# A change to a kernel

A Trainium2 kernel in raw Bass. Each change is traced through the code before it is run; then its result is given, and at the end why.

## The inputs

From the reference program:

~~~python
kernel_name = 'mk_seq_preln_d1_jaxref_r4_5c7816'
_drawn_inputs = setup_inputs
def setup_inputs(seed: int=0):
    np.random.seed(seed)
    _w = jnp.asarray
    def _L0_attn_setup():
        import jax, jax.numpy as jnp
        import numpy as np
        B, S, H = (2, 512, 512)
        NH, HD = (16, H // 16)
        WINDOW = 256
        THETA = 10000.0
        EPS = 1e-06
        def rmsnorm(x, w):
            var = jnp.mean(jnp.square(x), axis=-1, keepdims=True)
            return x * jax.lax.rsqrt(var + EPS) * w
        def rope(x, cos, sin):
            d2 = x.shape[-1] // 2
            x1, x2 = (x[..., :d2], x[..., d2:])
            c = cos[None, :, None, :]
            s = sin[None, :, None, :]
            return jnp.concatenate([x1 * c - x2 * s, x2 * c + x1 * s], axis=-1)
        key = jax.random.key(seed)
        k1, k2, k3 = jax.random.split(key, 3)
        sc = 1.0 / np.sqrt(H)
        return {'hidden_states': jax.random.normal(k1, (B, S, H), dtype=jnp.float32), 'Wqkv': jax.random.normal(k2, (H, 3 * H), dtype=jnp.float32) * sc, 'q_norm_w': jnp.ones((H,), dtype=jnp.float32), 'k_norm_w': jnp.ones((H,), dtype=jnp.float32), 'Wo': jax.random.normal(k3, (H, H), dtype=jnp.float32) * sc}
    _L0_attn_in = _L0_attn_setup()
    def _L0_ffn_setup():
        import jax, jax.numpy as jnp
        import numpy as np
        def ternary_quantize(t, threshold, scale):
            return jnp.where(t > threshold, scale, jnp.where(t < -threshold, -scale, 0.0)).astype(t.dtype)
        key = jax.random.key(seed)
        k1, k2, k3 = jax.random.split(key, 3)
        B, S, D = (4, 1024, 512)
        x = jax.random.normal(k1, (B, S, D), dtype=jnp.float32)
        weight = jax.random.normal(k2, (D, D), dtype=jnp.float32) * 0.02
        rram_variation = jax.random.normal(k3, (D, D), dtype=jnp.float32) * 0.05
        return {'x': x, 'weight': weight, 'rram_variation': rram_variation}
    _L0_ffn_in = _L0_ffn_setup()
    _d = {'L0_attn_hidden_states': _L0_attn_in['hidden_states'], 'L0_attn_Wqkv': _L0_attn_in['Wqkv'], 'L0_attn_q_norm_w': _L0_attn_in['q_norm_w'], 'L0_attn_k_norm_w': _L0_attn_in['k_norm_w'], 'L0_attn_Wo': _L0_attn_in['Wo'], 'L0_ffn_weight': _L0_ffn_in['weight'], 'L0_ffn_rram_variation': _L0_ffn_in['rram_variation']}
    _x0 = _d['L0_attn_hidden_states']
    _d['L0_attn_hidden_states'] = jax.random.normal(jax.random.fold_in(jax.random.key(seed), 1), (1, 2048, 512), dtype=_x0.dtype)
    del _x0
    return _d
def setup_inputs(seed=0):
    import zlib
    import numpy as np
    out = dict(_drawn_inputs(seed))
    spreads = {'L0_attn_q_norm_w': (1.0, 0.2), 'L0_attn_k_norm_w': (1.0, 0.2)}
    factors = {}
    for name, (base, spread) in spreads.items():
        noise = np.random.default_rng([zlib.crc32(name.encode()), seed]).standard_normal(out[name].shape)
        drawn = base * np.exp(spread * noise) if base else spread * noise
        out[name] = jnp.asarray(drawn.astype(out[name].dtype))
    for name, factor in factors.items():
        out[name] = (out[name] * factor).astype(out[name].dtype)
    return out
~~~

## The kernel

This version passes the check below. Parts that the changes do not touch are left out, as marked.

~~~python
from contextlib import ExitStack
import numpy as np
import concourse.bass as bass
from concourse import mybir
F32 = mybir.dt.float32
F32R = mybir.dt.float32r
BF16 = mybir.dt.bfloat16
U32 = mybir.dt.uint32
ALU = mybir.AluOpType
ACT = mybir.ActivationFunctionType
AX_X = mybir.AxisListType.X
P = 128
SEQ, DIM = 2048, 512
HEADS, HEAD_DIM = 16, 32
HALF = HEAD_DIM // 2
WINDOW = 256
TILES = SEQ // P
CHUNKS = DIM // P
GROUP = 512
GT = GROUP // P
GROUPS = SEQ // GROUP
PAIRS = TILES // 2
STEPS = HEADS * PAIRS
STACKED = 3 * HEAD_DIM
MAXROWS = 2
NSTACK = 3
ST_LAG = 10
PV_LAG = 11
# ... lines 29 to 36 left out
    def done(self, instruction):
        return instruction.then_inc(self.sem, 1)
    def wait(self, engine, i):
        if i >= 0:
            engine.wait_ge(self.sem, i + 1)
class Arrivals:
    def __init__(self, sem, parts=1):
        self.sem, self.parts = sem, parts
    def sent(self, instruction):
        return instruction.then_inc(self.sem, 16)
    def wait(self, engine, use):
        if use >= 0:
            engine.wait_ge(self.sem, 16 * self.parts * (use + 1))
def build(nc, x_d, wqkv_d, qkw_d, wo_d, wf_d, rram_d, cos_d, sin_d, ident_d, out_d):
    ctx = ExitStack()
    with ctx:
        def sb(name, shape, dt=F32):
            return ctx.enter_context(nc.sbuf_tensor(name, shape, dt))
        def steps(name):
            return Steps(ctx.enter_context(nc.semaphore(name)))
        def arrivals(name, parts=1):
            return Arrivals(ctx.enter_context(nc.semaphore(name)), parts)
        sum_scr = nc.dram_tensor("sum_scr", [2, HEADS, SEQ // 2], F32, kind="Internal").ap()
        rec_scr = nc.dram_tensor("rec_scr", [2, HEADS, SEQ // 2], F32, kind="Internal").ap()
        qk_scr = nc.dram_tensor("qk_scr", [2, HEADS, 3, HEAD_DIM, SEQ], F32, kind="Internal").ap()
# ... lines 62 to 64 left out
        wqk = region_w[:, 0:8192].rearrange("p (s k n) -> p s k n", s=2, k=CHUNKS)
# ... lines 66 to 72 left out
        region_t = sb("region_t", [P, 8192], F32R)
        x_t = [region_t[:, 4096 * i:4096 * (i + 1)].rearrange("p (s k t) -> p s k t", s=2, k=CHUNKS)
               for i in range(2)]
# ... lines 76 to 83 stand in the diff
        sqsum = region_o[:, 7168:8192].rearrange("p (i t) -> p i t", i=2)
        o_t = region_o[:, :].rearrange("p (c t) -> p c t", c=CHUNKS)
        v = sb("v", [P, TILES, DIM])
        region_m = sb("region_m", [P, 5120])
        x_in = region_m[:, 0:2048].rearrange("p (i n) -> p i n", i=GT)
# ... lines 89 to 91 left out
        o_stage = region_m[:, 3072:4096].rearrange("p (i t) -> p i t", i=2)
        x3 = region_m[:, 0:2048].rearrange("p (i n) -> p i n", i=4)
        x1 = region_m[:, 2048:4096].rearrange("p (i n) -> p i n", i=4)
        y3 = region_m[:, 4096:5120].rearrange("p (i n) -> p i n", i=2)
        normed = sb("normed", [P, 4, GROUP])
        out_stage = normed
# ... lines 98 to 103 stand in the diff
        ident = sb("ident", [P, P])
        ident_bf = sb("ident_bf", [P, P], BF16)
        ones = sb("ones", [P, P])
        mask = sb("mask", [P, 2, P])
        qkw = sb("qkw", [P, 8])
        ln_bias = sb("ln_bias", [P, 2])
        stats = sb("stats", [P, GT, 6])
        mean_var = sb("mean_var", [P, GT, 2])
        dev = sb("dev", [P, GT])
        rstd = sb("rstd", [P, GT])
        rms_dev = sb("rms_dev", [P, 2, GT])
        rms_rec = sb("rms_rec", [P, 2, GT])
# ... lines 116 to 121 left out
        below = stage_w[:, 0, 0:DIM].bitcast(BF16).rearrange("p (i n) -> p i n", i=2)
        xq = stage_w[:, 1, 0:DIM].bitcast(BF16).rearrange("p (i n) -> p i n", i=2)
        psum = ctx.enter_context(nc.psum_tensor("psum", [P, 8, 512], F32))
        BANK_XT, BANK_SUMS, BANK_PAIR, BANK_RMS = 0, 1, 2, 6
        BANK_ST, BANK_O = 4, 6
# ... lines 127 to 134 stand in the diff
        a_half = [arrivals(f"a_half{i}", 3) for i in range(4)]
        w_high, w_low = steps("w_high"), steps("w_low")
        bn, aggr, ln_dev, ln_rstd, xhat = (steps(n) for n in ("bn", "aggr", "ln_dev", "ln_rstd", "xhat"))
        xtr, xt_high, xt_low = steps("xtr"), steps("xt_high"), steps("xt_low")
        qk_mm, v_mm, v_out = steps("qk_mm"), steps("v_mm"), steps("v_out")
        roped, squared, rotated, sq_added = steps("roped"), steps("squared"), steps("rotated"), steps("sq_added")
        sq_mm, r_dev, r_rec, diag_s, rms_mm = (steps(n) for n in ("sq_mm", "r_dev", "r_rec", "diag_s", "rms_mm"))
        scaled, q_high, q_low, k_low = steps("scaled"), steps("q_high"), steps("q_low"), steps("k_low")
        a_stack = [[arrivals(f"a_stack{i}{half}", 3) for half in range(2)] for i in range(NSTACK)]
        a_ones = [arrivals(f"a_ones{i}") for i in range(NSTACK)]
        a_rows = [arrivals(f"a_rows{i}") for i in range(2)]
        a_stage = [arrivals(f"a_stage{i}", 3) for i in range(2)]
        a_sums, a_recs, a_bc = arrivals("a_sums"), arrivals("a_recs"), arrivals("a_bc", 4)
        a_wraw = [arrivals(f"a_wraw{i}") for i in range(2)]
        a_wraw2 = [arrivals(f"a_wraw2{i}", 2) for i in range(2)]
# ... lines 150 to 155 left out
        a_x3 = [arrivals(f"a_x3{i}") for i in range(4)]
        a_out = [arrivals(f"a_out{i}") for i in range(4)]
        o_high, o_low, wo_mm, x1_s = steps("o_high"), steps("o_low"), steps("wo_mm"), steps("x1_s")
# ... lines 159 to 165 left out
        def pair_free(engine, n):
# ... lines 167 to 169 left out
            if p < 4:
                roped.wait(engine, 4 * (4 * g + p) + 3)
# ... lines 172 to 182 stand in the diff
            return normed[:, n % 4, :].bitcast(F32R) if n < 8 * GROUPS - 4 else last_n[:, n % 4, :].bitcast(F32R)
        def buffer_free(engine, n):
            if n < 8 * GROUPS - 4:
                a_half[n % 4].wait(engine, n // 4 - 1)
        def low_wait(engine, n):
            if n in LOW_DVE:
                k_low.wait(engine, LOW_DVE.index(n))
# ... lines 190 to 195 left out
        LOW_DVE = [8 * GROUPS - 4, 8 * GROUPS - 3]
# ... lines 197 to 199 left out
        STAGED = {4 * c + 4 + PV_LAG: c for c in range(2 * HEADS)}
        after = {2 * c + half: 32 * c + 28 + PV_LAG + 6 * half for c in range(CHUNKS) for half in range(2)}
        LOAD_SUMS = {n + 2: u for u, n in after.items()}
        RECIP = {n + 5 + 2 * (u % 2): u for u, n in after.items()}
# ... lines 204 to 209 stand in the diff
        @block.sync
        def _(eng):
            def load_x(g):
                for i in range(GT):
                    a_x.sent(eng.dma_start(x_in[:, i, :], x_tiles[GT * g + i]))
            def load_wo(k):
                if k >= 2:
                    wo_low.wait(eng, k - 2)
                a_wraw[k % 2].sent(eng.dma_start(stage_w[:, k % 2, 0:DIM], wo_d[P * k:P * (k + 1), :]))
            def load_trig(g):
                cols = slice(GROUP * g, GROUP * (g + 1))
                a_trig[g % 2].sent(eng.dma_start(trig[:, g % 2, 0, :], cos_d[:, cols]))
                a_trig[g % 2].sent(eng.dma_start(trig[:, g % 2, 1, :], sin_d[:, cols]))
            def store_half(g, c):
                n = 8 * g + c
                qk, hg, half = c // 4, (c // 2) % 2, c % 2
                for s in range(3):
# ... lines 227 to 229 left out
                        low_wait(eng, n)
                    dst = qk_scr[qk, 8 * hg:8 * hg + 8, s, HALF * half:HALF * (half + 1),
# ... lines 232 to 244 stand in the diff
            a_zero.sent(eng.dma_start(ones_scr[MAXROWS:rest, :], rec_bc[0:rest - MAXROWS, :]))
            const_set.wait(eng, 3)
            a_zero.sent(eng.dma_start(ones_scr[0:MAXROWS, :].rearrange("r (b t) -> (r b) t", t=P),
# ... lines 248 to 256 stand in the diff
                if g:
                    for c in range(4, 8):
                        store_half(g - 1, c)
                if g + 2 < GROUPS:
                    xhat.wait(eng, GT * (g + 1) + 3)
                    load_x(g + 2)
                if g + 1 < GROUPS:
                    for c in range(4):
                        store_half(g, c)
            def load_stack(h, half):
                i = h % NSTACK
                cols = slice(half_from(h), SEQ) if half else slice(0, half_from(h))
# ... lines 269 to 271 left out
                else:
                    rows = P
                    a_zero.wait(eng, 0)
                    if i < 2:
                        qk_mm.wait(eng, 8 * GROUPS - 1)
                    else:
                        v_mm.wait(eng, TILES - 1)
                    if half == 0:
                        a_ones[i].sent(eng.dma_start(f32(k_stack[i][STACKED:P, :]), ones_scr))
                a_stack[i][half].sent(eng.dma_start(f32(q_stack[i][STACKED:rows, cols]),
# ... lines 282 to 285 left out
            for i in range(2):
                a_half[i].wait(eng, 2 * (GROUPS - 1) - 1)
# ... lines 288 to 290 left out
            for i in range(2):
                a_half[i].wait(eng, 2 * GROUPS - 1)
            load_stack(0, 1)
            load_stack(1, 0)
            def load_x3(t):
                if t >= 4:
                    x1_s.wait(eng, t - 4)
                a_x3[t % 4].sent(eng.dma_start(x3[:, t % 4, :], x_tiles[t]))
            for s in range(LAST):
                if s in M_TR:
# ... lines 301 to 303 left out
                    dst = q_stack[h % NSTACK][STACKED:STACKED + MAXROWS, 1024 * half:1024 * (half + 1)]
                    a_rows[c % 2].sent(eng.dma_start(f32(dst), f32(max_rows[:, c % 2, :])))
                if s == 6:
                    load_stack(1, 1)
                if s in (8, 12):
                    load_stack(2, (8, 12).index(s))
                if s in (7, 9, 11, 13):
                    store_half(GROUPS - 1, {7: 6, 9: 7, 11: 2, 13: 3}[s])
                if s == 20:
                    for i in range(2, 4):
                        a_half[i].wait(eng, 2 * GROUPS - 1)
# ... lines 315 to 318 left out
                if s in STAGED:
                    c = STAGED[s]
                    h, half = divmod(c, 2)
# ... lines 322 to 334 stand in the diff
                    a_recs.wait(eng, u)
                    o_done.wait(eng, 2 * (u - 2) + 1)
                    for h in range(4):
                        a_bc.sent(eng.dma_start(
                            rec_bc[HEAD_DIM * h:HEAD_DIM * (h + 1), 1024 * half:1024 * (half + 1)],
                            rec_scr[half, 4 * c + h:4 * c + h + 1, :].to_broadcast([HEAD_DIM, SEQ // 2])))
                if s in LOAD_SUMS:
                    u = LOAD_SUMS[s]
                    c, half = divmod(u, 2)
                    a_stage[half].wait(eng, 4 * c + 3)
                    recd.wait(eng, u - 2)
                    a_sums.sent(eng.dma_start(sums[:, u % 2, :], sum_scr[half, 4 * c:4 * c + 4, :].rearrange(
                        "h (i t) -> (h i) t", t=32)))
                if s in RECIP:
                    u = RECIP[s]
                    c, half = divmod(u, 2)
# ... lines 351 to 361 stand in the diff
                if s + 8 in TERN:
                    k = TERN.index(s + 8)
# ... lines 364 to 367 left out
                    a_wraw2[k % 2].sent(eng.dma_start(stage_w[:, k % 2, 0:DIM], wf_d[P * k:P * (k + 1), :]))
                    a_wraw2[k % 2].sent(eng.dma_start(stage_w[:, k % 2, DIM:2 * DIM], rram_d[P * k:P * (k + 1), :]))
            for t in range(TILES):
                if t + 4 < TILES:
                    load_x3(t + 4)
                if t >= 3:
                    out_s.wait(eng, t - 3)
                    a_out[(t - 3) % 4].sent(eng.dma_start(out_tiles[t - 3], out_stage[:, (t - 3) % 4, :]))
            for t in range(TILES - 3, TILES):
                out_s.wait(eng, t)
                a_out[t % 4].sent(eng.dma_start(out_tiles[t], out_stage[:, t % 4, :]))
            for i in range(4):
                a_out[i].wait(eng, TILES // 4 - 1)
        @block.tensor
        def _(eng):
# ... lines 383 to 411 stand in the diff
                if g == 0:
                    wv_high.wait(eng, CHUNKS - 1)
                    wv_low.wait(eng, CHUNKS - 1)
                j = 0
                for k in range(CHUNKS):
                    for a, b in SPLIT:
                        last = nc.tensor.matmul(psum[:, BANK_PAIR + 2 * (n % 2) + e, :],
                                                x_t[g % 2][:, b, k, P * i:P * (i + 1)],
                                                wv[:, a, k, :], start=(j == 0), stop=(j == 11))
                        j += 1
                v_mm.done(last)
            def sum_squares(g, s):
                sq_added.wait(eng, 6 * g + 3 * s + 2)
                r_dev.wait(eng, 2 * g + s - 1)
                for i in range(GT):
                    last = nc.tensor.matmul(psum[:, BANK_SUMS, i:i + 1], sqsum[:, s, P * i:P * (i + 1)],
                                            ones[:, 0:1], start=True, stop=True)
                sq_mm.done(last)
            def spread_rms(g, s):
                diag_s.wait(eng, GT * (2 * g + s) + GT - 1)
                if g:
                    scaled.wait(eng, 8 * (g - 1) + 4 * s + 3)
                rms_mm.done(nc.tensor.matmul(psum[:, BANK_RMS + s, :], ones[:, :], diag[:, s, :],
                                             start=True, stop=True))
            a_const.wait(eng, 0)
# ... lines 437 to 439 left out
            for g in range(GROUPS):
                xt_high.wait(eng, GT * g + 3)
                xt_low.wait(eng, GT * g + 3)
# ... lines 443 to 456 left out
            def scores(n):
# ... lines 458 to 465 left out
                elif n == 0:
                    r_dev.wait(eng, 2 * GROUPS - 1)
                    xt_low.wait(eng, TILES - 1)
# ... lines 469 to 471 left out
                for e in range(2):
                    qt = 2 * j + e
                    k0 = max(0, qt - 2)
                    last = nc.tensor.matmul(psum[:, 2 * (n % 2) + e, P * (k0 - qt + 2):3 * P],
# ... lines 476 to 486 left out
            def scores_t(n):
# ... lines 488 to 493 left out
                for e in range(2):
# ... lines 495 to 497 left out
                    last = nc.tensor.matmul(psum[:, BANK_ST + e, 0:P * (q1 - kt)],
# ... lines 499 to 501 left out
            def times_v(n):
# ... lines 503 to 505 left out
                if n % 4 == 0:
                    staged.wait(eng, c - 2)
                    if n == 0:
                        scaled.wait(eng, 8 * GROUPS - 1)
                cols = slice(P * (n % 4), P * (n % 4 + 1))
                for b in range(3):
                    for e in range(2):
# ... lines 513 to 517 left out
                        for r, w in ((2 * e, v[:, kt, HEAD_DIM * h:HEAD_DIM * (h + 1)]),
                                     (2 * e + 1, ones[:, 0:HEAD_DIM])):
                            last = nc.tensor.matmul(psum[32 * r:32 * r + 32, BANK_O + c % 2, cols], w, probs,
# ... lines 521 to 523 left out
            for s in range(STEPS + PV_LAG):
                if 0 <= s - ST_LAG < STEPS:
                    scores_t(s - ST_LAG)
                if s < STEPS:
                    scores(s)
                else:
                    if s - 2 < STEPS:
# ... lines 531 to 533 left out
                if s in W_TR:
                    k, d0 = transpose_w(W_TR[s])
                    for e in range(2):
                        last = nc.tensor.transpose(psum[:, 2 * (s % 2) + e, 3 * P:4 * P],
                                                   w_fold[:, k % 2, P * (d0 + e):P * (d0 + e + 1)], ident[:, :])
                    w_tr.done(last)
                if 0 <= s - PV_LAG < STEPS:
                    times_v(s - PV_LAG)
            def project_o(t, chunks):
                g, i = divmod(t, GT)
                if chunks[0] == 0:
                    if t >= 4:
                        x1_s.wait(eng, t - 4)
                    elif t == 0:
                        wo_high.wait(eng, CHUNKS - 1)
# ... lines 549 to 556 stand in the diff
                                                start=(c == 0 and a + b == 0), stop=(c == CHUNKS - 1 and a == 1))
                if chunks[-1] == CHUNKS - 1:
                    wo_mm.done(last)
            def transpose_xq(t):
# ... lines 561 to 564 left out
                for c in range(CHUNKS):
                    last = nc.tensor.transpose(psum[:, BANK_XQ + t % 2, 0:DIM // 2].bitcast(BF16)[:, P * c:P * (c + 1)],
                                               xq[:, t % 2, P * c:P * (c + 1)], ident_bf[:, :])
                xq_tr.done(last)
            def ffn(t):
# ... lines 570 to 574 left out
                else:
                    expd.wait(eng, 2 * STEPS - 1)
                j = 0
                for c in range(CHUNKS):
                    for a in range(2):
                        last = nc.tensor.matmul(psum[:, BANK_FFN + t % 2, :], xq_t[t % 2][:, c, :], wf[:, a, c, :],
                                                start=(j == 0), stop=(j == 7))
                        j += 1
                ffn_mm.done(last)
            m_row.wait(eng, 2 * HEADS - 1)
            for t in range(GT):
                project_o(t, range(CHUNKS - 1))
            for t in range(TILES + 3):
                if t < TILES:
                    project_o(t, range(CHUNKS - 1 if t < GT else 0, CHUNKS))
# ... lines 590 to 594 left out
        def _(eng):
            const_set.wait(eng, 3)
            def ln_sqrt(g):
                aggr.wait(eng, GT * g + 3)
                ln_rstd.wait(eng, g - 1)
                ln_dev.done(nc.scalar.activation(dev[:, :], mean_var[:, :, 1], ACT.Sqrt, bias=ln_bias[:, 0:1]))
            def high_x(t):
                xtr.wait(eng, t)
                g, i = divmod(t, GT)
# ... lines 604 to 610 stand in the diff
                    qk_mm.wait(eng, 8 * g + c)
                    m = 4 * g + p - 1
                    if m >= 0:
                        sq_added.wait(eng, 3 * (m // 2) + (0 if m % 2 == 0 else 2))
                    squared.done(nc.scalar.activation(square[:, half, :],
                                                      psum[:, BANK_PAIR + 2 * ((6 * g + p) % 2) + half, :],
                                                      ACT.Square))
            def rms_sqrt(g, s):
# ... lines 619 to 622 left out
                r_dev.done(nc.scalar.activation(rms_dev[:, s, :], psum[:, BANK_SUMS, 0:GT], ACT.Sqrt,
                                                bias=ln_bias[:, 1:2], scale=1.0 / DIM))
            def evacuate_v(g, p, e):
                t = GT * g + 2 * p + e
                v_mm.wait(eng, t)
                v_out.done(nc.scalar.copy(v[:, t, :], psum[:, BANK_PAIR + 2 * ((6 * g + 4 + p) % 2) + e, :]))
            def high_qk(g, c):
                n = 8 * g + c
                scaled.wait(eng, n)
# ... lines 632 to 642 stand in the diff
                for p in range(4):
                    squares(g, p)
                    if p == 2:
                        rms_sqrt(g, 0)
                    if g + 1 < GROUPS:
                        high_x(GT * (g + 1) + p)
# ... lines 649 to 657 stand in the diff
                    high_qk(g, 2 * e)
                    high_qk(g, 2 * e + 1)
                rms_sqrt(g, 1)
                for e in range(2):
                    evacuate_v(g, 1, e)
                    if g + 1 == GROUPS:
                        high_qk(g, 4 + 2 * e)
                        high_qk(g, 5 + 2 * e)
            def exponentials(n):
                h, j = head_pair(n)
                pv.wait(eng, n - 3)
                if n == 0:
                    xtr.wait(eng, TILES - 1)
                    roped.wait(eng, 16 * GROUPS - 1)
                for e in range(2):
                    st.wait(eng, 2 * n + e)
                    cols = P * min(3, TILES - 2 * j - e)
                    expd.done(nc.scalar.activation(prob[:, n % NPT, e, 0:cols], psum[:, BANK_ST + e, 0:cols],
                                                   ACT.Exp, scale=SCALE))
            def stage(c):
                pv.wait(eng, 4 * c + 3)
                if c >= 2:
                    a_stage[c % 2].wait(eng, c // 2 - 1)
                staged.done(nc.scalar.copy(o_stage[:, c % 2, :], psum[:, BANK_O + c % 2, :]))
            def high_o(g, chunks):
                for c in chunks:
                    o_done.wait(eng, GROUPS * c + g)
                    if g < 2 and c == 0:
                        st.wait(eng, TILES * (HEADS - 2 + g) - 1)
                    if g >= 2:
                        wo_mm.wait(eng, GT * (g - 2) + 3)
                    o_high.done(nc.scalar.copy(o_split[g % 2][:, 0, c, :], o_t[:, c, GROUP * g:GROUP * (g + 1)]))
            for s in range(STEPS + PV_LAG + 2):
                if 0 <= s - ST_LAG < STEPS:
# ... lines 692 to 694 left out
                if s in EARLY_O:
                    high_o(0, [EARLY_O.index(s)])
                if s in WO_S:
                    k = WO_S.index(s)
                    if k == 0:
                        for i in range(4):
# ... lines 701 to 710 stand in the diff
                    dev3.done(nc.scalar.activation(dev[:, t % 4:t % 4 + 1], mean_var[:, t % 4, 1:2], ACT.Sqrt,
                                                   bias=ln_bias[:, 0:1]))
                if 0 <= t - 2 < TILES:
# ... lines 714 to 716 left out
                    xq_out.done(nc.scalar.copy(
                        xq_t[u % 2][:, :, :],
                        psum[:, BANK_XQ + u % 2, 0:DIM // 2].bitcast(BF16).rearrange("p (c t) -> p c t", c=CHUNKS)))
        @block.gpsimd
        def _(eng):
# ... lines 722 to 758 left out
            for g in range(GROUPS):
# ... lines 760 to 765 left out
                for c in range(4):
                    low_qk(g, c)
# ... lines 768 to 774 stand in the diff
                if n + ST_LAG - 2 in EARLY_O:
                    low_o(0, EARLY_O.index(n + ST_LAG - 2))
# ... lines 777 to 781 left out
                if j < PAIRS - 1:
                    far = prob[:, n % NPT, :, 2 * P:3 * P]
# ... lines 784 to 793 stand in the diff
            def ln_stats(g):
                for i in range(GT):
                    a_x.wait(eng, g)
                    xhat.wait(eng, GT * (g - 1) + i)
                    bn.done(vec.bn_stats(stats[:, i, :], x_in[:, i, :]))
                for i in range(GT):
                    bn.wait(eng, GT * g + i)
                    aggr.done(vec.bn_aggr(mean_var[:, i, :], stats[:, i, :]))
            def ln_recip(g):
                ln_dev.wait(eng, g)
                ln_rstd.done(vec.reciprocal(rstd[:, :], dev[:, :]))
            def normalise(t):
                g, i = divmod(t, GT)
                ln_rstd.wait(eng, g)
                xtr.wait(eng, t - 2)
                xhat.done(vec.tensor_scalar(x_hat[:, t % 2, :], x_in[:, i, :], mean_var[:, i, 0:1],
                                            rstd[:, i:i + 1], ALU.subtract, ALU.mult))
            def low_x(t):
# ... lines 812 to 824 stand in the diff
                    roped.done(vec.scalar_tensor_tensor(rope[:, i, :], psum[:, banks + half, :],
                                                        qkw[:, 2 * p + half:2 * p + half + 1],
                                                        trig[:, g % 2, s, :], ALU.mult, ALU.mult))
            def rms_recip(g, s):
                m = 2 * g + s
                r_dev.wait(eng, m)
                r_rec.done(vec.reciprocal(rms_rec[:, s, :], rms_dev[:, s, :]))
# ... lines 832 to 834 left out
                for i in range(GT):
                    diag_s.done(vec.tensor_scalar(diag[:, s, P * i:P * (i + 1)], ident[:, :],
                                                  rms_rec[:, s, i:i + 1], None, ALU.mult))
            def scale_qk(g, c):
# ... lines 839 to 842 left out
                scaled.done(vec.tensor_tensor(f32(low_buffer(n)), unit[:, c, :], psum[:, BANK_RMS + s, :],
                                              ALU.mult))
            def low_w(k):
# ... lines 846 to 862 stand in the diff
                if more:
                    ln_stats(g + 1)
                    ln_recip(g + 1)
                    normalise(t)
                    normalise(t + 1)
                for p in range(4):
                    rope_products(g, p)
                    if more:
                        low_x(t + p)
                        if p < 2:
                            normalise(t + 2 + p)
# ... lines 874 to 880 stand in the diff
                                                          ALU.subtract))
                    if p == 2:
# ... lines 883 to 886 left out
            def fill(h):
                if h == 0:
                    r_dev.wait(eng, 2 * GROUPS - 1)
                else:
                    maxed.wait(eng, PAIRS * h - 2)
                filled.done(vec.memset(psum[:, 0:2, 0:P], LOWEST))
            def merge(n):
# ... lines 894 to 898 left out
                merged.done(vec.copy_predicated(psum[:, 2 * (n % 2):2 * (n % 2) + 2, 0:P], mask[:, :, :].bitcast(U32),
                                                psum[:, 2 * (n % 2):2 * (n % 2) + 2, 2 * P:3 * P]))
# ... lines 901 to 913 left out
            def split_maxima(c):
# ... lines 915 to 918 left out
                cols = neg_max[:, h % 2, PAIRS * half:PAIRS * (half + 1)]
# ... lines 920 to 940 left out
            def split_wf(i, s):
                k, d0 = i // 2, 2 * (i % 2)
                w_tr.wait(eng, i)
                for e in range(2):
                    src = psum[:, 2 * (s % 2) + e, 3 * P:4 * P]
# ... lines 946 to 954 left out
            def divide(i):
                c, g = divmod(i, GROUPS)
                cols = slice(GROUP * g, GROUP * (g + 1))
# ... lines 958 to 1064 left out
~~~

## The check

Each version is built for the chip and then run in the instruction-level simulator with its race detector on. The run must end, and the outputs must be finite and agree with the reference within bounds. A version can fail by a data race, a semaphore race, a deadlock, NaN or inf, wrong values, a read of memory that it has not written, or a refusal by the build. The simulator fills memory that was never written with NaN and refuses most reads of bytes that still belong to an earlier tile.

## Change 1, to the kernel above

~~~diff
--- before.py
+++ after.py
@@ -76,8 +76,6 @@
         wo = region_t[:, 0:4096].rearrange("p (s k n) -> p s k n", s=2, k=CHUNKS)
         wf = region_t[:, 4096:8192].rearrange("p (s k n) -> p s k n", s=2, k=CHUNKS)
         region_o = sb("region_o", [P, 8192])
-        qk_raw = region_o[:, 0:4096].rearrange("p (k n) -> p k n", k=CHUNKS)
-        v_raw = region_o[:, 4096:6144].rearrange("p (k n) -> p k n", k=CHUNKS)
         rope = region_o[:, 0:2048].rearrange("p (i t) -> p i t", i=4)
         unit = region_o[:, 2048:6144].rearrange("p (i t) -> p i t", i=8)
         square = region_o[:, 6144:7168].rearrange("p (i t) -> p i t", i=2)
@@ -98,6 +96,7 @@
         half_h = sb("half_h", [P, 4, GROUP], F32R)
         last_h = region_t[:, 0:2048].rearrange("p (i t) -> p i t", i=4)
         stage_w = sb("stage_w", [P, 2, 1024])
+        v_raw = stage_w[:, :, :].rearrange("p i (a n) -> p (i a) n", a=2)
         rec_bc = sb("rec_bc", [P, SEQ])
         last_n = rec_bc[:, :].rearrange("p (i t) -> p i t", i=4)
         diag = sb("diag", [P, 2, GROUP])
@@ -127,8 +126,9 @@
         BANK_WO, BANK_XQ, BANK_FFN = 0, 6, 4
         zero_set, a_zero = steps("zero_set"), arrivals("a_zero", 3)
         const_set, mask_set, ident_cast = steps("const_set"), steps("mask_set"), steps("ident_cast")
-        a_const = arrivals("a_const", 2)
-        a_w = [[arrivals(f"a_w{part}{k}") for k in range(CHUNKS)] for part in range(2)]
+        a_const, a_qkw = arrivals("a_const"), arrivals("a_qkw")
+        a_wqk = [arrivals(f"a_wqk{p}") for p in range(4)]
+        a_wv = arrivals("a_wv")
         wv_high, wv_low = steps("wv_high"), steps("wv_low")
         a_x = arrivals("a_x", GT)
         a_trig = [arrivals(f"a_trig{i}", 2) for i in range(2)]
@@ -172,11 +172,18 @@
                 squared.wait(engine, 8 * g + 2 * p + 1)
             else:
                 v_out.wait(engine, 4 * g + 2 * (p - 4) + 1)
-        def w_halves(k):
+        def qk_raw(p):
+            if p < 2:
+                return region_o[:, 1024 * p:1024 * (p + 1)].rearrange("p (k n) -> p k n", k=CHUNKS)
+            return normed[:, 2 * p - 4:2 * p - 2, :].rearrange("p i (a n) -> p (i a) n", a=2)
+        def w_halves(p):
             for half in range(2):
-                yield (qk_raw[:, k, :].rearrange("c (g h x f) -> c x g h f", g=4, x=2, f=HALF)[:, half],
-                       lambda s, half=half: wqk[:, s, k, :].rearrange(
-                           "c (g x h f) -> c x g h f", g=4, x=2, f=HALF)[:, half])
+                yield (qk_raw(p).rearrange(
+                           "c k (h x f) -> c x k h f", x=2, f=HALF)[:, half],
+                       lambda s, half=half: wqk[:, s, :, 256 * p + P * half:256 * p + P * (half + 1)].rearrange(
+                           "c k (h f) -> c k h f", f=HALF))
+        def xt_bank(t):
+            return (BANK_XT, BANK_RMS, BANK_RMS + 1, BANK_SUMS)[t] if t < GT else BANK_XT
         def high_buffer(n):
             return half_h[:, n % 4, :] if n < 8 * GROUPS - 4 else last_h[:, n % 4, :]
         def low_buffer(n):
@@ -204,6 +211,8 @@
         SPREAD = {n + 7 + 2 * (u % 2): u for u, n in after.items()}
         DIVIDE = {n + 11 + 2 * (u % 2) + q: 2 * u + q for u, n in after.items() for q in range(2)}
         EARLY_O = [STEPS - 3, STEPS + 1, STEPS + 5]
+        SPLIT_O = [(0, 0), (0, 1), (0, 2), (1, 0), (1, 1), (1, 2), (0, 3), (1, 3)] + [
+            (g, c) for g in (2, 3) for c in range(CHUNKS)]
         LAST = STEPS + 32
         WO_S = [16, 20, 24, 28]
         block = ctx.enter_context(nc.Block())
@@ -232,13 +241,14 @@
                                  GROUP * g:GROUP * (g + 1)]
                     a_half[n % 4].sent(eng.dma_start(dst, f32(high_buffer(n) if high else low_buffer(n))))
             load_x(0)
-            for dst, src in ((ident, ident_d), (qkw, qkw_d)):
-                a_const.sent(eng.dma_start(dst[:, :], src))
-            for k in range(CHUNKS):
-                a_w[0][k].sent(eng.dma_start(qk_raw[:, k, :], wqkv_d[P * k:P * (k + 1), 0:2 * DIM]))
+            a_const.sent(eng.dma_start(ident[:, :], ident_d))
+            w_rows = wqkv_d.rearrange("(k p) n -> p k n", p=P)
+            for p in range(4):
+                cols = slice(256 * p, 256 * (p + 1))
+                a_wqk[p].sent(eng.dma_start(qk_raw(p), w_rows[:, :, cols]))
+            a_qkw.sent(eng.dma_start(qkw[:, :], qkw_d))
             load_trig(0)
-            for k in range(CHUNKS):
-                a_w[1][k].sent(eng.dma_start(v_raw[:, k, :], wqkv_d[P * k:P * (k + 1), 2 * DIM:3 * DIM]))
+            a_wv.sent(eng.dma_start(v_raw, w_rows[:, :, 2 * DIM:3 * DIM]))
             zero_set.wait(eng, 0)
             rest = P - STACKED
             a_zero.sent(eng.dma_start(zero_scr, rec_bc[0:rest, :]))
@@ -248,9 +258,11 @@
                                       ones[0:MAXROWS * SEQ // P, :]))
             xhat.wait(eng, GT - 1)
             load_x(1)
-            for k in range(2):
-                load_wo(k)
             for g in range(GROUPS):
+                if g == 1:
+                    wv_low.wait(eng, CHUNKS - 1)
+                    for k in range(2):
+                        load_wo(k)
                 if g + 1 < GROUPS:
                     roped.wait(eng, 16 * (g - 1) + 15)
                     load_trig(g + 1)
@@ -322,13 +334,13 @@
                     staged.wait(eng, c)
                     tokens = slice(1024 * half, 1024 * (half + 1))
                     rows = HEAD_DIM * (h % 4)
+                    dst = sum_scr[half, h, :].rearrange("(j e t) -> e j t", e=2, t=P)
+                    src = o_stage[HEAD_DIM:HEAD_DIM + 65:64, c % 2, :].rearrange("p (j t) -> p j t", t=P)
+                    a_stage[c % 2].sent(eng.dma_start(dst, src))
                     for e in range(2):
                         dst = o_t[rows:rows + HEAD_DIM, h // 4, tokens].rearrange("p (j e t) -> p e j t", e=2, t=P)
                         src = o_stage[64 * e:64 * e + HEAD_DIM, c % 2, :].rearrange("p (j t) -> p j t", t=P)
                         a_stage[c % 2].sent(eng.dma_start(dst[:, e], src))
-                    dst = sum_scr[half, h, :].rearrange("(j e t) -> e j t", e=2, t=P)
-                    src = o_stage[HEAD_DIM:HEAD_DIM + 65:64, c % 2, :].rearrange("p (j t) -> p j t", t=P)
-                    a_stage[c % 2].sent(eng.dma_start(dst, src))
                 if s in SPREAD:
                     u = SPREAD[s]
                     c, half = divmod(u, 2)
@@ -351,11 +363,11 @@
                     recd.wait(eng, u)
                     a_recs.sent(eng.dma_start(rec_scr[half, 4 * c:4 * c + 4, :].rearrange("h (i t) -> (h i) t", t=32),
                                               recs[:, u % 2, :]))
-                if s == STEPS + PV_LAG + 1:
+                if s in (STEPS + PV_LAG + 1, STEPS + PV_LAG + 3):
                     expd.wait(eng, 2 * STEPS - 1)
                     selected.wait(eng, 2 * STEPS - HEADS - 1)
                     pv.wait(eng, STEPS - 1)
-                    for t in range(4):
+                    for t in ((0, 1) if s == STEPS + PV_LAG + 1 else (2, 3)):
                         load_x3(t)
                 if s + 6 in WO_S[2:]:
                     load_wo(WO_S.index(s + 6))
@@ -383,29 +395,27 @@
             SPLIT = ((0, 0), (0, 1), (1, 0))
             def transpose_x(t):
                 xhat.wait(eng, t)
-                xt_high.wait(eng, t - 1)
-                xt_low.wait(eng, t - 1)
+                if t >= GT:
+                    xt_high.wait(eng, t - 1)
+                    xt_low.wait(eng, t - 1)
                 for k in range(CHUNKS):
-                    last = nc.tensor.transpose(psum[:, BANK_XT, P * k:P * (k + 1)],
+                    last = nc.tensor.transpose(psum[:, xt_bank(t), P * k:P * (k + 1)],
                                                x_hat[:, t % 2, P * k:P * (k + 1)], ident[:, :])
                 xtr.done(last)
             def project_qk(g, p):
                 n = 6 * g + p
                 pair_free(eng, n)
-                order = [(half, k) for half in range(2) for k in range(CHUNKS)]
-                if n == 0:
-                    order = [(half, k) for k in range(CHUNKS) for half in range(2)]
-                for half, k in order:
-                    if n == 0 and half == 0:
-                        w_high.wait(eng, 2 * k + 1)
-                        w_low.wait(eng, 2 * k + 1)
-                    for a, b in SPLIT:
-                        w = wqk[:, a, k, 256 * p + P * half:256 * p + P * (half + 1)]
-                        last = nc.tensor.matmul(psum[:, BANK_PAIR + 2 * (n % 2) + half, :], w,
-                                                x_t[g % 2][:, b, k, :], start=(k == 0 and a + b == 0),
-                                                stop=(k == CHUNKS - 1 and a == 1))
-                    if k == CHUNKS - 1:
-                        qk_mm.done(last)
+                for half in range(2):
+                    if g == 0:
+                        w_high.wait(eng, 2 * p + half)
+                        w_low.wait(eng, 2 * p + half)
+                    for k in range(CHUNKS):
+                        for a, b in SPLIT:
+                            w = wqk[:, a, k, 256 * p + P * half:256 * p + P * (half + 1)]
+                            last = nc.tensor.matmul(psum[:, BANK_PAIR + 2 * (n % 2) + half, :], w,
+                                                    x_t[g % 2][:, b, k, :], start=(k == 0 and a + b == 0),
+                                                    stop=(k == CHUNKS - 1 and a == 1))
+                    qk_mm.done(last)
             def project_v(g, p, e):
                 n, i = 6 * g + 4 + p, 2 * p + e
                 pair_free(eng, n)
@@ -549,8 +559,8 @@
                         wo_low.wait(eng, CHUNKS - 1)
                         maxed.wait(eng, STEPS - 1)
                 for c in chunks:
-                    o_high.wait(eng, CHUNKS * g + c)
-                    o_low.wait(eng, CHUNKS * g + c)
+                    o_high.wait(eng, SPLIT_O.index((g, c)))
+                    o_low.wait(eng, SPLIT_O.index((g, c)))
                     for a, b in SPLIT:
                         last = nc.tensor.matmul(psum[:, BANK_WO + t % 4, :],
                                                 o_split[g % 2][:, a, c, P * i:P * (i + 1)], wo[:, b, c, :],
@@ -604,7 +614,7 @@
                 if g >= 2:
                     v_mm.wait(eng, GT * (g - 2) + 3)
                 xt_high.done(nc.scalar.copy(x_t[g % 2][:, 0, :, P * i:P * (i + 1)],
-                                            psum[:, BANK_XT, :].rearrange("p (k t) -> p k t", k=CHUNKS)))
+                                            psum[:, xt_bank(t), :].rearrange("p (k t) -> p k t", k=CHUNKS)))
             def squares(g, p):
                 for half in range(2):
                     c = 2 * p + half
@@ -632,11 +642,14 @@
                 buffer_free(eng, n)
                 q_high.done(nc.scalar.copy(high_buffer(n), f32(low_buffer(n))))
             ln_sqrt(0)
-            for k in range(CHUNKS):
-                high_x(k)
-                a_w[0][k].wait(eng, 0)
-                for raw, kept in w_halves(k):
+            def high_w(p):
+                a_wqk[p].wait(eng, 0)
+                for raw, kept in w_halves(p):
                     w_high.done(nc.scalar.copy(kept(0), raw))
+            high_w(0)
+            for t in range(GT):
+                high_x(t)
+            high_w(1)
             for g in range(GROUPS):
                 if g + 1 < GROUPS:
                     ln_sqrt(g + 1)
@@ -649,9 +662,11 @@
                     if p < 2 and g:
                         high_qk(g - 1, 4 + 2 * p)
                         high_qk(g - 1, 5 + 2 * p)
-                    if p == 1 and g == 0:
+                    if p < 2 and g == 0:
+                        high_w(2 + p)
+                    if p == 2 and g == 0:
+                        a_wv.wait(eng, 0)
                         for k in range(CHUNKS):
-                            a_w[1][k].wait(eng, 0)
                             wv_high.done(nc.scalar.copy(wv[:, 0, k, :], v_raw[:, k, :]))
                 for e in range(2):
                     evacuate_v(g, 0, e)
@@ -701,10 +716,12 @@
                             a_half[i].wait(eng, 2 * GROUPS - 1)
                     a_wraw[k % 2].wait(eng, k // 2)
                     wo_high.done(nc.scalar.copy(wo[:, 0, k, :], stage_w[:, k % 2, 0:DIM]))
+            high_o(1, range(CHUNKS - 1))
             high_o(0, [CHUNKS - 1])
+            high_o(1, [CHUNKS - 1])
             for t in range(TILES + 2):
                 if t < TILES:
-                    if t % GT == 1 and t // GT + 1 < GROUPS:
+                    if t % GT == 1 and 1 < t // GT + 1 < GROUPS:
                         high_o(t // GT + 1, range(CHUNKS))
                     aggr3.wait(eng, t)
                     rstd3.wait(eng, t - 4)
@@ -768,7 +785,7 @@
             for c in range(4, 8):
                 low_qk(GROUPS - 1, c)
             def low_o(g, c):
-                o_high.wait(eng, CHUNKS * g + c)
+                o_high.wait(eng, SPLIT_O.index((g, c)))
                 o_low.done(nc.gpsimd.tensor_tensor(o_split[g % 2][:, 1, c, :], o_t[:, c, GROUP * g:GROUP * (g + 1)],
                                                    f32(o_split[g % 2][:, 0, c, :]), ALU.subtract))
             for n in range(STEPS):
@@ -784,10 +801,8 @@
                     selected.done(nc.gpsimd.affine_select(out=far, in_=far, compare_op=ALU.is_ge, fill=0.0,
                                                           base=WINDOW - 1 - 2 * P, pattern=[[0, 2], [-1, P]],
                                                           channel_multiplier=1))
-            low_o(0, CHUNKS - 1)
-            for g in range(1, GROUPS):
-                for c in range(CHUNKS):
-                    low_o(g, c)
+            for g, c in SPLIT_O[CHUNKS - 1:]:
+                low_o(g, c)
         @block.vector
         def _(eng):
             vec = nc.vector
@@ -812,13 +827,14 @@
                 g, i = divmod(t, GT)
                 xt_high.wait(eng, t)
                 xt_low.done(vec.tensor_tensor(x_t[g % 2][:, 1, :, P * i:P * (i + 1)],
-                                              psum[:, BANK_XT, :].rearrange("p (k t) -> p k t", k=CHUNKS),
+                                              psum[:, xt_bank(t), :].rearrange("p (k t) -> p k t", k=CHUNKS),
                                               f32(x_t[g % 2][:, 0, :, P * i:P * (i + 1)]), ALU.subtract))
             def rope_products(g, p):
                 m = 4 * g + p
                 banks = BANK_PAIR + 2 * ((6 * g + p) % 2)
                 squared.wait(eng, 8 * g + 2 * p + 1)
                 a_trig[g % 2].wait(eng, g // 2)
+                a_qkw.wait(eng, 0)
                 for i, (half, s) in enumerate(((0, 0), (1, 1), (1, 0), (0, 1))):
                     if m:
                         rotated.wait(eng, 2 * (m - 1) + i // 2)
@@ -846,17 +862,18 @@
                 for i, (raw, kept) in enumerate(w_halves(k)):
                     w_high.wait(eng, 2 * k + i)
                     w_low.done(vec.tensor_tensor(kept(1), raw, f32(kept(0)), ALU.subtract))
-            a_const.wait(eng, 0)
-            ident_cast.done(vec.tensor_copy(ident_bf[:, :], ident[:, :]))
             ln_stats(0)
             ln_recip(0)
             normalise(0)
             normalise(1)
-            for k in range(CHUNKS):
-                low_x(k)
-                if k < 2:
-                    normalise(2 + k)
-                low_w(k)
+            low_w(0)
+            for t in range(GT):
+                low_x(t)
+                if t < 2:
+                    normalise(2 + t)
+            low_w(1)
+            a_const.wait(eng, 0)
+            ident_cast.done(vec.tensor_copy(ident_bf[:, :], ident[:, :]))
             for g in range(GROUPS):
                 more = g + 1 < GROUPS
                 t = GT * (g + 1)
@@ -874,7 +891,9 @@
                     if p < 2 and g:
                         scale_qk(g - 1, 4 + 2 * p)
                         scale_qk(g - 1, 5 + 2 * p)
-                    if p == 1 and g == 0:
+                    if p < 2 and g == 0:
+                        low_w(2 + p)
+                    if p == 2 and g == 0:
                         for k in range(CHUNKS):
                             wv_high.wait(eng, k)
                             wv_low.done(vec.tensor_tensor(wv[:, 1, k, :], v_raw[:, k, :], f32(wv[:, 0, k, :]),
~~~

### Trace

1. Hunks in order.
- `qk_raw` and `v_raw` views leave `region_o`; `v_raw` becomes a view of `stage_w`.
- `a_const` drops to one part; `a_qkw`, `a_wqk[4]` and `a_wv` replace `a_w`.
- `qk_raw(p)` covers `region_o` 0:2048 and `normed`; `w_halves(p)` goes by column block; `xt_bank` uses banks 0, 6, 7, 1.
- `SPLIT_O` gives a new order of `o_high`/`o_low`.
- Initial DMAs are regrouped; `load_wo(0)` and `load_wo(1)` move to g == 1 behind `wv_low`.
- The `sum_scr` DMA goes first in a stage; `load_x3` is split over two steps.
- PE: `transpose_x` has no bank wait for t < 4; `project_qk` waits per half; `project_o` uses the new indices.
- ACT, Pool and DVE follow the weight order and the `o_split` order.

2. Shapes. `stage_w` is [128,2,1024]; `(i a) n` with a=2 gives [128,4,512], as `w_rows[:, :, 1024:1536]` does. `qk_raw(0)` is columns 0:1024 as [128,4,256]; `qk_raw(2)` is `normed[:, 0:2, :]` with strides 512 and 256, which merge to 4 blocks of 256. Each DMA's partitions stay in dim 0 on the SBUF side. No SBUF tensor is added.

3. Does the permutation hold? The old raw column was g*256+h*32+x*16+f and the kept one g*256+x*128+h*16+f. The new raw block p holds h*32+x*16+f; `[:, half]` gives [128,4,8,16], and kept is 256p+128*half+h*16+f. With g=p they are the same, for every k. The lambda binds `half`, and `p` is fixed inside one generator. Three free dimensions on both sides agree.

4. Counts. `high_w(p)` adds two to `w_high`, eight in all; `low_w(p)` waits 2p+i, then adds to `w_low`. PE waits 2p+half before each half, which is exactly the written 128 columns over all k. `a_wqk[p].wait(eng, 0)` needs 16, from one DMA each; DVE gets that arrival through `w_high`. `a_wv` is likewise waited by ACT before `wv_high`.

5. Reuse of `region_o` 0:2048. `rope` writes all of it in `rope_products(0,0)`. Its `squared` wait leads back to `w_low` 0 and 1, but could `low_w(1)` still be reading columns 1024:2048? ACT's reads are closed by `low_w(1)`'s `w_high.wait` of 2 and 3. DVE's own reads come earlier in a strict FIFO, and between them stand `ln_stats(1)` with `bn.wait(eng, GT * g + i)` and a wait on `ln_dev`: `bn` increments follow `low_w(1)` on the same engine. The rope write comes well after the reads.

6. Reuse of `normed`. `scale_qk(0, c)` is its next writer, on DVE. `low_w(2)` and `low_w(3)` stand in iterations p = 0 and 1, each behind ACT's `w_high`. The scale needs `BANK_RMS`, hence `diag_s` from a later DVE instruction. Both raw readers are finished by then.

7. Reuse of `stage_w`. `wv_low.wait(eng, CHUNKS - 1)` precedes `load_wo`, and each `wv_low` follows its `wv_high`, so both readers are done. Would sync's new wait close a cycle? Before it, sync issues `load_trig(1)`, waits xhat 7, loads group 2 and stores the first four halves of group 0. `wv_low` needs group 1's x and DVE iteration p=2, neither of which needs sync's g=1 work. `unit` no longer overlaps `v_raw`.

8. PSUM banks in the prologue. Tiles 0 to 3 go to banks 0, 6, 7 and 1, each fresh. ACT reads tile t, then DVE reads it after `xt_high.wait(eng, t)`; ACT may be on t+1, in another bank. Tile 4 returns to bank 0 behind `xt_high` and `xt_low` 3. `sum_squares` in bank 1 and `spread_rms` in 6 and 7 follow the group's wait on both for 3. `x_hat` is protected by `xtr.wait(eng, t - 2)`. Pair banks are 2 to 5, so none meet.

9. Startup cycle? ACT: `ln_sqrt(0)`, `high_w(0)`, x 0..3, `high_w(1)`. DVE: stats, reciprocal, normalise 0 and 1, `low_w(0)`, then `low_x(0)` and normalise 2, which needs xtr 0. PE transposes with `xhat` and `a_const`. No loop arises.

10. Middle of group 0. `project_qk(0,2)` needs `low_w(2)`, behind `low_x(4)` on DVE and `high_x(4)` on ACT, hence transpose 4 must precede it on PE. `project_qk(0,3)` needs transpose 5 likewise. `project_v(0,...)` needs `wv_low`, now behind `rms_sqrt(0,0)` and transpose 6 on ACT. PE's order there is in lines left out (443 to 456). An order of one transpose per projection, with the sum before transpose 7 and V, satisfies all. This remains a residual risk.

11. Constants. `ident` is first read by PE after `a_const.wait(eng, 0)`, and on DVE by `ident_cast` after its own wait, ahead of `diag`. `qkw` is read in `rope_products` after `a_qkw.wait(eng, 0)`. `ln_stats(0)` needs neither.

12. Stage DMAs. The three still go on `a_stage[c % 2]`, and every printed wait demands full multiples of 48, so their order does not matter. `x3` slots 2 and 3 load at s=141; LAST is 160, and sync waits on no `x1_s` before the tail, so the split locks nothing.

13. `SPLIT_O`. ACT issues (0,0),(0,1),(0,2) early, then (1,0),(1,1),(1,2),(0,3),(1,3), then g=2 at t=5 and g=3 at t=9, since `1 < t // GT + 1 < GROUPS` drops t=1. That is the list exactly. Pool does indices 0..2 in its loop and `SPLIT_O[3:]` afterwards. PE's (0,3) waits index 6, that is value 7; it includes `high_o(1,2)`, which needs o_done 9, earlier than the 12 that (0,3) needs. No divide printed depends on `o_high`.

14. Is the earlier `o_split[1]` write safe? `high_o(1, 0)` waits `st` 239, the end of head 14; its aliasing lines are left out. The wait formula pairs g with that stack, and the low part follows `o_high`. For g=2 the wait on wo_mm 3 stands.

15. Weighing: no fault is established. The riskiest new access is the rope write over `qk_raw(1)`, closed by `w_high.wait(eng, 2 * k + i)` and the later `bn.wait` on the same queue. What remains open is a lock from PE's unseen order in group 0, with a race over a hidden alias behind it. A pass is the forecast.

Verdict before the run: it passes the check (chance of passing: 84 in 100).

### Result

The version passed the check.

## Why change 1 passed

A near version failed with a data race:

~~~text
RaceCondition: Single-core race (core 0)
READ(region_o) without proper synchronization with prior op WRITE(region_o) which is DVE instruction #35, but this READ is only synchronized with DVE instructions through #32.
Prior Instruction I-6838 : DVE TensorScalarPtr out=[dt.float32@region_o_set+512:[[8192, 128], [1, 512]]] in=[dt.float32@psum_set+1536:[[4096, 128], [1, 512]], dt.float32@qkw_set+1:[[8, 128], [1, 1]], dt.float32@region_m_set+3584:[[5120, 128], [1, 512]]] op0=AluOpType.mult reverse0=False op1=AluOpType.mult reverse1=False apply_transpose=False is_tensor_scalar_addr=False is_scalar_tensor_tensor=True is_tensor_tensor_scan=False negate_second_output=False  update:S[roped]++1
[cut]
~~~

From that version to this one:

~~~diff
--- before.py
+++ after.py
@@ -77,6 +77,4 @@
         wf = region_t[:, 4096:8192].rearrange("p (s k n) -> p s k n", s=2, k=CHUNKS)
         region_o = sb("region_o", [P, 8192])
-        qk_raw = region_o[:, 0:4096].rearrange("p (k n) -> p k n", k=CHUNKS)
-        v_raw = region_o[:, 4096:6144].rearrange("p (k n) -> p k n", k=CHUNKS)
         rope = region_o[:, 0:2048].rearrange("p (i t) -> p i t", i=4)
         unit = region_o[:, 2048:6144].rearrange("p (i t) -> p i t", i=8)
@@ -99,4 +97,5 @@
         last_h = region_t[:, 0:2048].rearrange("p (i t) -> p i t", i=4)
         stage_w = sb("stage_w", [P, 2, 1024])
+        v_raw = stage_w[:, :, :].rearrange("p i (a n) -> p (i a) n", a=2)
         rec_bc = sb("rec_bc", [P, SEQ])
         last_n = rec_bc[:, :].rearrange("p (i t) -> p i t", i=4)
@@ -174,7 +173,11 @@
             else:
                 v_out.wait(engine, 4 * g + 2 * (p - 4) + 1)
+        def qk_raw(p):
+            if p < 2:
+                return region_o[:, 1024 * p:1024 * (p + 1)].rearrange("p (k n) -> p k n", k=CHUNKS)
+            return normed[:, 2 * p - 4:2 * p - 2, :].rearrange("p i (a n) -> p (i a) n", a=2)
         def w_halves(p):
             for half in range(2):
-                yield (qk_raw[:, :, 256 * p:256 * (p + 1)].rearrange(
+                yield (qk_raw(p).rearrange(
                            "c k (h x f) -> c x k h f", x=2, f=HALF)[:, half],
                        lambda s, half=half: wqk[:, s, :, 256 * p + P * half:256 * p + P * (half + 1)].rearrange(
@@ -243,5 +246,5 @@
             for p in range(4):
                 cols = slice(256 * p, 256 * (p + 1))
-                a_wqk[p].sent(eng.dma_start(qk_raw[:, :, cols], w_rows[:, :, cols]))
+                a_wqk[p].sent(eng.dma_start(qk_raw(p), w_rows[:, :, cols]))
             a_qkw.sent(eng.dma_start(qkw[:, :], qkw_d))
             load_trig(0)
@@ -256,7 +259,9 @@
             xhat.wait(eng, GT - 1)
             load_x(1)
-            for k in range(2):
-                load_wo(k)
             for g in range(GROUPS):
+                if g == 1:
+                    wv_low.wait(eng, CHUNKS - 1)
+                    for k in range(2):
+                        load_wo(k)
                 if g + 1 < GROUPS:
                     roped.wait(eng, 16 * (g - 1) + 15)
~~~

The easiest place to break is the late weight split. `high_w(2 + p)` and `low_w(2 + p)` now run inside group 0. On DVE `low_w(2)` comes after `rope_products(0, 0)` has written `rope`, which is `region_o` columns 0:2048, and no printed wait orders ACT's `high_w(2)` against those writes.

In the near version `qk_raw` was [P, 4, 1024] over `region_o` 0:4096. Block 2 of chunk k=0 lay at 512:768 and block 3 at 768:1024. The message names a DVE write at `region_o_set+512`, 512 wide, incrementing `roped`: `rope[:, 1, :]`, exactly over both. The reader is not printed. It is likely ACT's raw copy in `high_w(2)`, which waits for the DMA but not for `roped`. An ordering wait alone would leave rope products where weights should be.

Here `return normed[:, 2 * p - 4:2 * p - 2, :]...` puts blocks 2 and 3 outside `region_o`. Blocks 0 and 1 stay there, but `low_w(1)` waits for both ACT copies before the rope writes. Before the change, all QK weights were split before the group loop.

`v_raw` moved as well: its old columns 4096:6144 are `unit` slots 4 to 7. In `stage_w` it must precede `load_wo`, and `wv_low.wait(eng, CHUNKS - 1)` orders that. The `v_raw` hazard was not run separately.

The rule, that a buffer may be overwritten only after its last reader, comes from the code and the message.

The trace in hindsight. The forecast was right. Steps 5 to 7 decided it: they follow the three raw buffers to their next writers. Step 5 covers the `region_o` columns that the near run's message concerns, and step 6 closes the blocks moved to `normed`.

Step 12 is false in "slots 2 and 3 load at s=141": `STEPS + PV_LAG + 3` is 128 + 11 + 3 = 142, still below `LAST` = 160, so its conclusion stands.

Step 10 rested on PE's left-out order in group 0, and step 14 on left-out aliasing of `o_split`. The pass shows that neither trips this check. It does not settle the chip.

To carry over. When a load or split of staged data is moved later, past the first write of a buffer that shares its bytes, compare the column ranges of each raw block with that write and find the wait that ends its last read.
